# A change to a kernel

A Trainium2 kernel in raw Bass. Each change is traced through the code before it is run; then its result is given, and at the end why.

## The kernel

This version passes the check below. Parts that the changes do not touch are left out, as marked.

~~~python
from contextlib import ExitStack
import numpy as np
import concourse.bass as bass
from concourse import mybir
F32 = mybir.dt.float32
BF16 = mybir.dt.bfloat16
ALU = mybir.AluOpType
ACT = mybir.ActivationFunctionType
AX = mybir.AxisListType
ds = bass.ds
P = 128
B, L, D = 64, 32, 256
S = 257
NH, HD = 16, 16
T = B * L
NT = T // P
BT = P // L
DC = D // P
KC = 2
SW = S + 1
HG = 4
NG = NH // HG
LN_EPS = 1e-5
MH, MP = 32, 64
MG, MN = 8, 64
HPG = MH // MG
TAPS = 4
D_IN = MH * MP
CONV = D_IN + 2 * MG * MN
D_PROJ = D_IN + CONV + MH
CH = D_IN // P
CB = MG * MN // P
CC = CONV // P
RMS_EPS = 1e-5
LOG_CUT, LOG_TOP = 40.0, 80.0
LOG_INF = 88.722839
LOG_FLOOR = -200.0
QSCALE = float(HD) ** -0.5
def wait(eng, sem, value):
    if not (isinstance(value, int) and value <= 0):
        eng.wait_ge(sem, value)
class Shared:
    def __init__(self, nc, ctx):
        def sb(name, shape, dt=F32):
            return ctx.enter_context(nc.sbuf_tensor(name, shape, dt))
# ... lines 46 to 52 left out
        self.in_w = ctx.enter_context(nc.semaphore("in_mixer_w"))
def const_masks(pool, sh, qmask, omask, made):
    n = 0
    def done(ins):
        nonlocal n
        n += 1
        ins.then_inc(made, 1)
        pool.wait_ge(made, n)
    def select(t, pattern, base, mult, op=ALU.is_ge, fill=0.0):
        done(pool.affine_select(out=t, in_=t, compare_op=op, fill=fill, base=base,
                                pattern=pattern, channel_multiplier=mult))
    done(pool.memset(sh.ident[:, :], 0.0))
    select(sh.ident[:, :], [[-1, P]], 0, 1, ALU.not_equal, 1.0)
    later = sh.later[:, :].rearrange("p (b s) -> p b s", b=BT)
    done(pool.memset(sh.later[:, :], 1.0))
    select(later, [[-L, BT], [-1, L]], -1, 1)
    select(later, [[L, BT], [0, L]], L - 1, -1)
    causal = sh.causal[:, :].rearrange("p (b t) -> p b t", b=BT)
    done(pool.memset(sh.causal[:, :], 1.0))
    select(causal, [[L, BT], [1, L]], 0, -1)
    select(causal, [[-L, BT], [0, L]], 0, 1)
    done(pool.memset(qmask[:, :], 1.0))
    select(qmask[:, :], [[-HD, 8]], 0, 1)
# ... lines 76 to 81 left out
N_MASKS = 14
def query_phase(nc, a, sh, at):
    with ExitStack() as ctx:
        def sb(name, shape, dt=F32):
            return ctx.enter_context(nc.sbuf_tensor(name, shape, dt))
        def sem(name):
            return ctx.enter_context(nc.semaphore(name))
# ... lines 89 to 102 left out
        pT = ctx.enter_context(nc.psum_tensor("q_pT", [P, 2, 512], F32))
        pQ = ctx.enter_context(nc.psum_tensor("q_pQ", [P, 2, 512], F32))
        pV = ctx.enter_context(nc.psum_tensor("q_pV", [P, 512], F32))
# ... lines 106 to 109 left out
        tailT_ps, tailT_ok, vtail_ps, vtail_ok, out_v, bqs_ok, x_ok = (
            sem(n) for n in ("tailT_ps", "tailT_ok", "vtail_ps", "vtail_ok", "out_v", "bqs_ok", "x_ok"))
        x_rows = a["x"].rearrange("(t b) l d -> t (b l) d", b=BT)
        with nc.Block() as block:
            @block.sync
            def _(sp):
                def load_x(t, b):
                    sp.dma_start(xin[:, b, :], x_rows[ds(t, 1), :, :].rearrange("a p d -> p (a d)")
                                 ).then_inc(in_x[b], 16)
                load_x(0, 0)
                load_x(1, 1)
                sp.dma_start(wq[:], a["wq"].rearrange("(c p) n -> p c n", p=P)).then_inc(in_w, 16)
                sp.dma_start(bq[:], a["bq"].rearrange("(c p) -> p c", p=P), allow_slow_non_contiguous=True).then_inc(in_w, 16)
                sp.dma_start(bo[:], a["bo"].partition_broadcast(P)).then_inc(in_w, 16)
                sp.dma_start(tail_rows[:], a["ctx"][:, S - 1, :]).then_inc(in_tail, 16)
                sp.dma_start(at.wk[:], a["wk"].rearrange("(c p) n -> p c n", p=P)).then_inc(in_v, 16)
                sp.dma_start(at.wv[:], a["wv"].rearrange("(c p) n -> p c n", p=P)).then_inc(in_v, 16)
                sp.dma_start(at.wo[:], a["wo"].rearrange("(c p) n -> p c n", p=P)).then_inc(in_v, 16)
                sp.dma_start(at.bk[:], a["bk"].rearrange("(c p) -> p c", p=P), allow_slow_non_contiguous=True).then_inc(in_v, 16)
                sp.dma_start(at.bv[:], a["bv"].partition_broadcast(P)).then_inc(in_v, 16)
                with sp.Fori(1, NT // 2) as i:
                    for b in range(2):
                        sp.wait_ge(x_ok, 2 * i + b - 1)
                        load_x(2 * i + b, b)
                sp.wait_ge(vtail_ok, 1)
                sp.dma_start(at.vtail_dram, vtail[:]).then_inc(out_v, 16)
                sp.wait_ge(out_v, 16)
            @block.gpsimd
            def _(pool):
                const_masks(pool, sh, at.qmask, at.omask, made)
            @block.scalar
            def _(act):
                act.wait_ge(in_w, 48)
                act.activation(bqs[:], bq[:], ACT.Copy, scale=QSCALE).then_inc(bqs_ok, 1)
                act.wait_ge(bqs_ok, 1)
                act.wait_ge(tailT_ps, 1)
                act.activation(at.tailT[:], pV[:, 0:DC * B].rearrange("p (c b) -> p c b", c=DC),
                               ACT.Copy).then_inc(tailT_ok, 1)
                def step(t, b):
                    act.wait_ge(var_ok, t + 1)
                    act.activation(std[:, b:b + 1], var[:, b:b + 1], ACT.Sqrt).then_inc(std_ok, 1)
                    act.wait_ge(xnT_ps, t + 1)
                    act.activation(xnT[:, b], pT[:, b, 0:D].rearrange("p (c n) -> p c n", c=DC),
                                   ACT.Copy).then_inc(xnT_ok, 1)
                    act.wait_ge(q_ps, t + 1)
                    for c in range(DC):
                        act.activation(at.qT[:, c, ds(t * P, P)], pQ[:, b, c * P:(c + 1) * P], ACT.Identity,
                                       bias=bqs[:, c:c + 1], scale=QSCALE).then_inc(q_ok, 1)
                with act.Fori(0, NT // 2) as i:
                    for b in range(2):
                        step(2 * i + b, b)
            @block.vector
            def _(dve):
                dve.wait_ge(made, N_MASKS)
                dve.tensor_reduce(sh.upto[:, :], sh.causal[:, :].rearrange("p (b t) -> p t b", b=BT),
                                  AX.X, ALU.add).then_inc(made_dve, 1)
                dve.memset(at.v[:, :, KC * D:], 0.0).then_inc(made_dve, 1)
                dve.wait_ge(in_w, 48)
                def tile(t, b):
                    k = 4 * t
                    dve.wait_ge(in_x[b], (t - b) * 8 + 16)
                    dve.bn_stats(stats[:, b, :], xin[:, b, :]).then_inc(small, 1)
                    dve.wait_ge(small, k + 1)
                    dve.tensor_tensor(sh.x[:, ds(t, 1), :].rearrange("p a d -> p (a d)"), xin[:, b, :], bo[:],
                                      ALU.add).then_inc(small, 1)
                    dve.bn_aggr(mv[:, b, :], stats[:, b, :]).then_inc(small, 1)
                    dve.wait_ge(small, k + 3)
                    dve.tensor_scalar(var[:, b:b + 1], mv[:, b, 1:2], LN_EPS, None, ALU.add).then_inc(var_ok, 1)
                    dve.wait_ge(std_ok, t + 1)
                    dve.reciprocal(rstd[:, b:b + 1], std[:, b:b + 1]).then_inc(small, 1)
                    dve.wait_ge(small, k + 4)
                    dve.tensor_scalar(xn[:, b, :], xin[:, b, :], mv[:, b, 0:1], rstd[:, b:b + 1],
                                      ALU.subtract, ALU.mult).then_inc(x_ok, 1)
                with dve.Fori(0, NT // 2) as i:
                    for b in range(2):
                        tile(2 * i + b, b)
                dve.wait_ge(vtail_ps, 1)
                dve.wait_ge(in_v, 80)
                dve.tensor_tensor(vtail[:], pV[0:B, 128:128 + D], at.bv[0:B, :], ALU.add).then_inc(vtail_ok, 1)
            @block.tensor
            def _(pe):
                pe.wait_ge(made, N_MASKS)
                pe.wait_ge(in_tail, 16)
                for c in range(DC):
                    ins = pe.transpose(pV[:, c * B:(c + 1) * B], tail_rows[:, c * P:(c + 1) * P],
                                       sh.ident[0:B, 0:B])
                ins.then_inc(tailT_ps, 1)
                pe.wait_ge(tailT_ok, 1)
                pe.wait_ge(in_v, 80)
                for c in range(DC):
                    ins = pe.matmul(pV[0:B, 128:128 + D], at.tailT[:, c, :], at.wv[:, c, :],
                                    start=(c == 0), stop=(c == DC - 1))
                ins.then_inc(vtail_ps, 1)
                pe.wait_ge(in_w, 48)
                def tile(t, b):
                    pe.wait_ge(x_ok, t + 1)
                    for c in range(DC):
                        ins = pe.transpose(pT[:, b, c * P:(c + 1) * P], xn[:, b, c * P:(c + 1) * P], sh.ident[:])
                    ins.then_inc(xnT_ps, 1)
                    pe.wait_ge(xnT_ok, t + 1)
                    for c in range(DC):
                        for e in range(DC):
                            ins = pe.matmul(pQ[:, b, c * P:(c + 1) * P], wq[:, e, c * P:(c + 1) * P],
                                            xnT[:, b, e, :], start=(e == 0), stop=(e == DC - 1))
                    ins.then_inc(q_ps, 1)
                with pe.Fori(0, NT // 2) as i:
                    for b in range(2):
                        tile(2 * i + b, b)
class Attention:
    def __init__(self, nc, ctx):
        def sb(name, shape, dt=F32):
            return ctx.enter_context(nc.sbuf_tensor(name, shape, dt))
        self.qT = sb("qT", [P, DC, T])
        self.wk = sb("wk", [P, DC, D])
        self.wv = sb("wv", [P, DC, D])
        self.wo = sb("wo", [P, DC, D])
        self.bk = sb("bk", [P, DC])
        self.bv = sb("bv", [P, D])
        self.tailT = sb("tailT", [P, DC, B])
        self.qmask = sb("qmask", [P, 8])
        self.omask = sb("omask", [P, D])
        self.v = sb("v", [P, 2, KC * D + 64])
        self.vtail_dram = nc.dram_tensor("vtail_dram", (B, D), F32).ap()
def attention_phase(nc, a, sh, at):
    with ExitStack() as ctx:
        def sb(name, shape, dt=F32):
            return ctx.enter_context(nc.sbuf_tensor(name, shape, dt))
        def ps(name):
            return ctx.enter_context(nc.psum_tensor(name, [P, 512], F32))
        def sem(name):
            return ctx.enter_context(nc.semaphore(name))
        NBUF = 4
        rows = sb("ctx_rows", [P, NBUF, KC * D])
        vtb = sb("vtb", [P, NBUF, D])
        ctxT = sb("ctxT", [P, 2, DC, SW])
        kT = sb("kT", [P, 2, DC, SW])
        qbd = sb("qbd", [P, 2, DC, 8 * L])
        prob = sb("prob", [P, 2, NG, SW])
        nmax = sb("nmax", [P, 2, NG])
        rsum = sb("rsum", [P, 2, NG])
        rinv = sb("rinv", [P, 2, NG])
        probT = sb("probT", [P, 2, 2, KC, P])
        tailpv = sb("tailpv", [P, 2, D])
        omr = sb("omr", [P, 2, D])
        oadd = sb("oadd", [P, 2, D])
        onrm = sb("onrm", [P, 2, D])
        oT = sb("oT", [P, DC, P])
        pX = [ps(f"a_pX{i}") for i in range(3)]
        pS = [ps(f"a_pS{i}") for i in range(2)]
        pP = ps("a_pP")
        pO = ps("a_pO")
        pY = ps("a_pY")
        in_rows = [sem(f"in_rows{i}") for i in range(NBUF)]
        in_vtb = [sem(f"in_vtb{i}") for i in range(NBUF)]
        (ctxT_ps, k_ps, v_ps, s_ps, pT_ps, o_ps, oT_ps, y_ps) = (sem("a_" + n) for n in (
            "ctxT_ps", "k_ps", "v_ps", "s_ps", "pT_ps", "o_ps", "oT_ps", "y_ps"))
        (ctxT_ok, k_ok, p_ok) = (sem("a_" + n) for n in ("ctxT_ok", "k_ok", "p_ok"))
        (tail_ok, v_ok, max_ok, pT_ok, rinv_ok, oadd_ok, onrm_ok, oT_ok, x1_ok) = (
            sem("a_" + n) for n in ("tail_ok", "v_ok", "max_ok", "pT_ok", "rinv_ok", "oadd_ok", "onrm_ok",
                                    "oT_ok", "x1_ok"))
        (qbd_ok, tailpv_ok, omr_ok) = (sem("a_" + n) for n in ("qbd_ok", "tailpv_ok", "omr_ok"))
        ctx_rows = a["ctx"][:, 0:KC * P, :].rearrange("b (p j) d -> b p (j d)", j=KC)
        def steps(eng, step, last):
            step(0, 0, 0)
            for j in range(1, BT + 1):
                step(j, j, 0)
            with eng.Fori(1, NT - 1) as t:
                for j in range(1, BT + 1):
                    step(t * BT + j, j, t)
            for j in range(1, BT):
                step((NT - 1) * BT + j, j, NT - 1)
            last()
        with nc.Block() as block:
            @block.sync
            def _(sp):
                def load(k, i):
                    sp.dma_start(rows[:, i, :], ctx_rows[ds(k, 1), :, :].rearrange("a p n -> p (a n)")
                                 ).then_inc(in_rows[i], 16)
                    sp.dma_start(vtb[:, i, :], at.vtail_dram[ds(k, 1), :].rearrange("a n -> (a n)")
                                 .partition_broadcast(P)).then_inc(in_vtb[i], 16)
                for i in range(NBUF):
                    load(i, i)
                sp.dma_start(sh.w_in[:], a["in_w"].rearrange("(c p) n -> p c n", p=P)).then_inc(sh.in_w, 16)
                sp.dma_start(sh.w_out[:], a["out_w"].rearrange("(j p) n -> p j n", p=P)).then_inc(sh.in_w, 16)
                with sp.Fori(1, B // NBUF) as t:
                    for i in range(NBUF):
                        sp.wait_ge(ctxT_ps, t * NBUF + i - NBUF + 1)
                        sp.wait_ge(tailpv_ok, t * NBUF + i - NBUF + 1)
                        load(t * NBUF + i, i)
            @block.gpsimd
            def _(pool):
                def spread_q(k, i):
                    for c in range(DC):
                        ins = pool.tensor_tensor(
                            qbd[:, i, c, :].rearrange("p (h l) -> p h l", h=8),
                            at.qT[:, c, ds(k * L, L)].unsqueeze(1).broadcast_to((P, 8, L)),
                            at.qmask[:, :].unsqueeze(2).broadcast_to((P, 8, L)), ALU.mult)
                    ins.then_inc(qbd_ok, 1)
                def tail_and_mask(k, i, r):
                    pool.wait_ge(in_vtb[r], (k - r) * 4 + 16)
                    pool.wait_ge(rinv_ok, k + 1)
                    pool.tensor_tensor(tailpv[:, i, :].rearrange("p (g d) -> p g d", g=NG),
                                       vtb[:, r, :].rearrange("p (g d) -> p g d", g=NG),
                                       prob[:, i, :, S - 1:S].broadcast_to((P, NG, D // NG)),
                                       ALU.mult).then_inc(tailpv_ok, 1)
                    pool.tensor_tensor(omr[:, i, :].rearrange("p (g d) -> p g d", g=NG),
                                       at.omask[:, :].rearrange("p (g d) -> p g d", g=NG),
                                       rinv[:, i, :].unsqueeze(2).broadcast_to((P, NG, D // NG)),
                                       ALU.mult).then_inc(omr_ok, 1)
                def step(k, j, t):
                    if not isinstance(k, int) or k > 0:
                        tail_and_mask(k - 1, (j - 1) % 2, (j - 1) % NBUF)
                    if not (isinstance(k, int) and k == B - 1):
                        pool.wait_ge(s_ps, 4 * k)
                        spread_q(k + 1, (j + 1) % 2)
                spread_q(0, 0)
                steps(pool, step, lambda: tail_and_mask(B - 1, 1, NBUF - 1))
            @block.scalar
            def _(act):
                def keys(k, i, c):
                    act.wait_ge(k_ps, 2 * k + c + 1)
                    act.activation(kT[:, i, c, 0:S], pX[1 + c][:, 0:S], ACT.Identity,
                                   bias=at.bk[:, c:c + 1]).then_inc(k_ok, 1)
                def ctx_t(k, i):
                    act.wait_ge(ctxT_ps, k + 1)
                    act.activation(ctxT[:, i, :, 0:KC * P],
                                   pX[0][:, :].rearrange("p (c s) -> p c s", c=DC), ACT.Copy
                                   ).then_inc(ctxT_ok, 1)
                def step(k, j, t):
                    more = not (isinstance(k, int) and k == B - 1)
                    if more:
                        ctx_t(k + 1, (j + 1) % 2)
                    if not isinstance(k, int) or k > 0:
                        wait(act, tailpv_ok, k - 1)
                    for g in range(NG):
                        act.wait_ge(max_ok, 4 * k + g + 1)
                        act.activation(prob[:, j % 2, g, 0:S], pS[g % 2][:, 0:S], ACT.Exp,
                                       bias=nmax[:, j % 2, g:g + 1],
                                       accum_out=rsum[:, j % 2, g:g + 1]).then_inc(p_ok, 1)
                        if more and g % 2 == 1:
                            keys(k + 1, (j + 1) % 2, g // 2)
                ctx_t(0, 0)
                keys(0, 0, 0)
                keys(0, 0, 1)
                steps(act, step, lambda: None)
            @block.vector
            def _(dve):
                def tail(k, i):
                    dve.tensor_copy(ctxT[:, i, :, S - 1:S], at.tailT[:, :, ds(k, 1)]).then_inc(tail_ok, 1)
                def values(k, i):
                    dve.wait_ge(v_ps, k + 1)
                    dve.tensor_tensor(at.v[:, i, 0:KC * D].rearrange("p (j n) -> p j n", j=KC),
                                      pX[0][:, :].rearrange("p (j n) -> p j n", j=KC),
                                      at.bv[:, :].unsqueeze(1).broadcast_to((P, KC, D)), ALU.add
                                      ).then_inc(v_ok, 1)
                def row_max(k, i, g):
                    dve.wait_ge(s_ps, 4 * k + g + 1)
                    dve.tensor_reduce(nmax[:, i, g:g + 1], pS[g % 2][:, 0:S], AX.X, ALU.max,
                                      negate=True).then_inc(max_ok, 1)
                def prob_t(k, h):
                    dve.wait_ge(pT_ps, 2 * k + h + 1)
                    dve.tensor_copy(probT[:, h].rearrange("p g j n -> p (g j n)"), pP[:, :]).then_inc(pT_ok, 1)
                def recip(k, i):
                    dve.wait_ge(p_ok, 4 * k + 4)
                    dve.reciprocal(rinv[:, i, :], rsum[:, i, :]).then_inc(rinv_ok, 1)
                def norm(k, i):
                    dve.wait_ge(o_ps, k + 1)
                    dve.wait_ge(tailpv_ok, k + 1)
                    dve.tensor_tensor(oadd[:, i, :].rearrange("p (g d) -> p g d", g=NG),
                                      pO[:, :].rearrange("p (g d) -> p g d", g=NG)[:, :, 0:D // NG],
                                      tailpv[:, i, :].rearrange("p (g d) -> p g d", g=NG),
                                      ALU.add).then_inc(oadd_ok, 1)
                    dve.wait_ge(omr_ok, k + 1)
                    dve.wait_ge(oadd_ok, k + 1)
                    dve.tensor_tensor(onrm[:, i, :], oadd[:, i, :], omr[:, i, :], ALU.mult).then_inc(onrm_ok, 1)
                def out_t(k, j, t):
                    dve.wait_ge(oT_ps, k + 1)
                    if j == 0:
                        wait(dve, y_ps, t)
                    dve.tensor_reduce(oT[:, :, j * L:(j + 1) * L],
                                      pY[:, 0:D].rearrange("p (c h l) -> p c l h", c=DC, h=HG),
                                      AX.X, ALU.add).then_inc(oT_ok, 1)
                    if j == BT - 1:
                        dve.wait_ge(y_ps, t + 1)
                        x = sh.x[:, ds(t, 1), :].rearrange("p a d -> p (a d)")
                        dve.tensor_tensor(x, x, pY[:, D:2 * D], ALU.add).then_inc(x1_ok, 1)
                def step(k, j, t):
                    first = isinstance(k, int) and k == 0
                    more = not (isinstance(k, int) and k == B - 1)
                    if more:
                        tail(k + 1, (j + 1) % 2)
                    if not first:
                        recip(k - 1, (j - 1) % 2)
                    for h in range(2):
                        row_max(k, j % 2, 2 * h)
                        row_max(k, j % 2, 2 * h + 1)
                        if not first:
                            prob_t(k - 1, h)
                    if not first:
                        norm(k - 1, (j - 1) % 2)
                    if more:
                        values(k + 1, (j + 1) % 2)
                    if not first:
                        out_t(k - 1, j - 1, t)
                tail(0, 0)
                values(0, 0)
                def last():
                    recip(B - 1, 1)
                    prob_t(B - 1, 0)
                    prob_t(B - 1, 1)
                    norm(B - 1, 1)
                    out_t(B - 1, BT - 1, NT - 1)
                steps(dve, step, last)
            @block.tensor
            def _(pe):
                def ctx_t(k, i, r):
                    pe.wait_ge(in_rows[r], (k - r) * 4 + 16)
                    wait(pe, v_ok, k)
                    for c in range(DC):
                        for s in range(KC):
                            ins = pe.transpose(pX[0][:, (c * KC + s) * P:(c * KC + s + 1) * P],
                                               rows[:, r, s * D + c * P:s * D + (c + 1) * P], sh.ident[:])
                    ins.then_inc(ctxT_ps, 1)
                def keys(k, i, c):
                    if c == 0:
                        pe.wait_ge(ctxT_ok, k + 1)
                        pe.wait_ge(tail_ok, k + 1)
                        wait(pe, k_ok, 2 * k)
                    for e in range(DC):
                        ins = pe.matmul(pX[1 + c][:, 0:S], at.wk[:, e, c * P:(c + 1) * P],
                                        ctxT[:, i, e, 0:S], start=(e == 0), stop=(e == DC - 1))
                    ins.then_inc(k_ps, 1)
                def values(k, i):
                    for s in range(KC):
                        for e in range(DC):
                            ins = pe.matmul(pX[0][:, s * D:(s + 1) * D], ctxT[:, i, e, s * P:(s + 1) * P],
                                            at.wv[:, e, :], start=(e == 0), stop=(e == DC - 1))
                    ins.then_inc(v_ps, 1)
                def scores(k, i, g):
                    if g == 0:
                        pe.wait_ge(qbd_ok, k + 1)
                    pe.wait_ge(k_ok, 2 * k + g // 2 + 1)
                    wait(pe, p_ok, 4 * k + g - 1)
                    pe.matmul(pS[g % 2][:, 0:S], qbd[:, i, g // 2, (g % 2) * P:(g % 2 + 1) * P],
                              kT[:, i, g // 2, 0:S], start=True, stop=True).then_inc(s_ps, 1)
                def prob_t(k, i, h):
                    pe.wait_ge(p_ok, 4 * k + 2 * h + 2)
                    wait(pe, pT_ok, 2 * k + h)
                    for g in range(2):
                        for s in range(KC):
                            ins = pe.transpose(pP[:, (g * KC + s) * P:(g * KC + s + 1) * P],
                                               prob[:, i, 2 * h + g, s * P:(s + 1) * P], sh.ident[:])
                    ins.then_inc(pT_ps, 1)
                def pv(k, i, g):
                    if g == 0:
                        wait(pe, oadd_ok, k)
                        pe.wait_ge(v_ok, k + 1)
                    pe.wait_ge(pT_ok, 2 * k + g // 2 + 1)
                    for s in range(KC):
                        ins = pe.matmul(pO[:, g * P:(g + 1) * P], probT[:, g // 2, g % 2, s, :],
                                        at.v[:, i, s * D + g * 64:s * D + g * 64 + P],
                                        start=(s == 0), stop=(s == KC - 1))
                    if g == NG - 1:
                        ins.then_inc(o_ps, 1)
                def out_t(k, i, j, t):
                    pe.wait_ge(onrm_ok, k + 1)
                    wait(pe, oT_ok, k)
                    if j == 0:
                        wait(pe, x1_ok, t)
                    for c in range(DC):
                        ins = pe.transpose(pY[:, c * P:(c + 1) * P], onrm[:, i, c * P:(c + 1) * P], sh.ident[:])
                    ins.then_inc(oT_ps, 1)
                    if j == BT - 1:
                        pe.wait_ge(oT_ok, k + 1)
                        for c in range(DC):
                            ins = pe.matmul(pY[:, D:2 * D], oT[:, c, :], at.wo[:, c, :],
                                            start=(c == 0), stop=(c == DC - 1))
                        ins.then_inc(y_ps, 1)
                def step(k, j, t):
                    first = isinstance(k, int) and k == 0
                    more = not (isinstance(k, int) and k == B - 1)
                    i, p = j % 2, (j - 1) % 2
                    for h in range(2):
                        scores(k, i, 2 * h)
                        if more and h == 0:
                            ctx_t(k + 1, (j + 1) % 2, (j + 1) % NBUF)
                        scores(k, i, 2 * h + 1)
                        if not first:
                            prob_t(k - 1, p, h)
                        if more:
                            keys(k + 1, (j + 1) % 2, h)
                        if not first:
                            pv(k - 1, p, 2 * h)
                            pv(k - 1, p, 2 * h + 1)
                    if more:
                        values(k + 1, (j + 1) % 2)
                    if not first:
                        out_t(k - 1, p, j - 1, t)
                ctx_t(0, 0, 0)
                keys(0, 0, 0)
                keys(0, 0, 1)
                values(0, 0)
                def last():
                    p = 1
                    for h in range(2):
                        prob_t(B - 1, p, h)
                        pv(B - 1, p, 2 * h)
                        pv(B - 1, p, 2 * h + 1)
                    out_t(B - 1, p, BT - 1, NT - 1)
                steps(pe, step, last)
class Chain:
    def __init__(self, eng, sem, per):
        self.eng, self.sem, self.per = eng, sem, per
    def begin(self, u, before=0):
        self.base, self.n = u * self.per + before, 0
    def __call__(self, ins):
        ins.then_inc(self.sem, 1)
        self.n += 1
    def settled(self, back=0):
        self.eng.wait_ge(self.sem, self.base + self.n - back)
    def end(self):
        assert self.n == self.per, (self.n, self.per)
def mamba_phase(nc, a, sh):
    NU = NT // 2
    W2 = 2 * P
    with ExitStack() as ctx:
        def sb(name, shape, dt=F32):
            return ctx.enter_context(nc.sbuf_tensor(name, shape, dt))
        def sem(name):
            return ctx.enter_context(nc.semaphore("m_" + name))
        norm_w = sb("norm_w", [P, DC])
        gate_w = sb("gate_w", [P, CH])
        conv_w = sb("conv_w", [P, CC, TAPS])
        conv_b = sb("conv_b", [P, CC])
        dskip = sb("dskip", [P, CH])
        dt_b = sb("dt_b", [P, MH])
        a_log = sb("a_log", [P, MH])
        a_over = sb("a_over", [P, MH])
        a_lo = sb("a_lo", [P, MH])
        a_hi = sb("a_hi", [P, MH])
        onecol = sb("onecol", [P, 2 * P])
        stats = sb("m_stats", [P, NT, 6])
        mv = sb("m_mv", [P, NT, 2])
        tmp = sb("m_tmp", [P, 2, NT])
        vv = sb("m_vv", [P, 2, NT])
        sd = sb("m_sd", [P, 2, NT])
        rs = sb("m_rs", [P, 2, NT])
        h = sb("m_h", [P, 2, D])
        xr = sb("m_xr", [P, 2, D])
        xrT = sb("m_xrT", [P, DC, W2])
        dtx = sb("dtx", [P, 2, MH])
        dtn = sb("dtn", [P, 2, MH])
        dtu = sb("dtu", [P, 2, MH])
        dtr = sb("dtr", [P, 2, MH])
        dtz = sb("dtz", [P, 2, MH])
        dtz2 = sb("dtz2", [P, 2, MH])
        dtp = sb("dtp", [P, 2, MH])
        dt = sb("dt", [P, 2, MH])
        la = sb("la", [P, 2, MH])
        r_ = sb("m_r", [P, 2, MH * L])
        dec = sb("dec", [P, 2, MH * L])
        xc = sb("xc", [P, CH + CB, W2])
        cpre = sb("cpre", [P, CB, W2])
        cz = sb("cz", [P, CB, 2, W2])
        gm = sb("gm", [P, 2, MG * P])
        sz = sb("sz", [P, CH, W2])
        s2 = sb("s2", [P, 2, MG, P])
        gv = sb("gv", [P, 2, MG])
        gsd = sb("gsd", [P, 2, MG])
        gr = sb("gr", [P, 2, MG])
        xt = sb("xt", [P, 2, 2, W2])
        wt = sb("wt", [P, 2, 2, HPG, P])
        gg = sb("gg", [P, 2, 2, W2])
        sq = sb("sq", [P, 2, 2, W2])
        pA = ctx.enter_context(nc.psum_tensor("m_pA", [P, 512], F32))
        pC = [ctx.enter_context(nc.psum_tensor(f"m_pC{i}", [P, 512], F32)) for i in range(2)]
        pZ = ctx.enter_context(nc.psum_tensor("m_pZ", [P, 512], F32))
        pM = ctx.enter_context(nc.psum_tensor("m_pM", [P, 1024], F32))
        pT = [ctx.enter_context(nc.psum_tensor(f"m_pT{i}", [P, 512], F32)) for i in range(2)]
        pO = (pT[0][:, :], pT[1][:, :], pM[:, 0:512], pM[:, 512:1024])
        (in_p, one_ok, w_ok, a_split, a_own, aexp_ok, a_ok) = (
            sem(n) for n in ("in_p", "one_ok", "w_ok", "a_split", "a_own", "aexp_ok", "a_ok"))
        (own, vv_ok, xr_ok, nabs_ok, la_ok, taps_ok, gm_ok, wv_ok, yadd_ok, gv_ok, gr_ok, acc_ok) = (
            sem(n) for n in ("own", "vv_ok", "xr_ok", "nabs_ok", "la_ok", "taps_ok", "gm_ok", "wv_ok",
                             "yadd_ok", "gv_ok", "gr_ok", "acc_ok"))
        (sd_ok, xrT_ok, dtu_ok, dec_e, tap0_ok, silu_ok, z_ok, xt_ok, sq_ok, gsd_ok) = (
            sem(n) for n in ("sd_ok", "xrT_ok", "dtu_ok", "dec_e", "tap0_ok", "silu_ok", "z_ok", "xt_ok",
                             "sq_ok", "gsd_ok"))
        (r_ok, dec_ok, wp_ok, gate_ok, s2_ok) = (sem(n) for n in ("r_ok", "dec_ok", "wp_ok", "gate_ok", "s2_ok"))
        (xrT_ps, dt_ps, m_ps, conv_ps, z_ps, g_ps, xt_ps, y_ps, ss_ps, o_ps) = (
            sem(n) for n in ("xrT_ps", "dt_ps", "m_ps", "conv_ps", "z_ps", "g_ps", "xt_ps", "y_ps", "ss_ps",
                             "o_ps"))
        FREE = 1
        NPAR = 7 + 1
        NCP = CC // 2
        AHEAD = 2 * CB // 2
        NS = MG // 2
        OWN = 23 + (TAPS - 2) * CC
        def pair(s):
            return MG + s if s < AHEAD else s - AHEAD
        def conv_out(j):
            return xc[:, j, :] if j < CH + CB else cpre[:, j - CH - CB, :]
        def weights(eng, g, q):
            return eng.tensor_tensor(
                wt[:, g % 2, q, :, :].rearrange("p h (b t) -> p h b t", b=BT),
                gm[:, q, g * P:(g + 1) * P].rearrange("p (b t) -> p b t", b=BT).unsqueeze(1)
                .broadcast_to((P, HPG, BT, L)),
                dec[:, q, HPG * g * L:HPG * (g + 1) * L].rearrange("p (h t) -> p h t", h=HPG).unsqueeze(2)
                .broadcast_to((P, HPG, BT, L)), ALU.mult)
        def passes(body):
            def run(eng):
                with eng.Fori(0, NU - 1) as u:
                    body(u, True)
                body(NU - 1, False)
            return run
        with nc.Block() as block:
            @block.sync
            def _(sp):
                with nc.allow_non_contiguous_dma(reason="a few small parameters"):
                    sp.dma_start(norm_w[:], a["norm_w"].rearrange("(c p) -> p c", p=P)).then_inc(in_p, 16)
                    sp.dma_start(gate_w[:], a["gate_w"].rearrange("(j p) -> p j", p=P)).then_inc(in_p, 16)
                    sp.dma_start(conv_w[:], a["conv_w"].rearrange("(j p) k -> p j k", p=P)).then_inc(in_p, 16)
                    sp.dma_start(conv_b[:], a["conv_b"].rearrange("(j p) -> p j", p=P)).then_inc(in_p, 16)
                    for i in range(2):
                        sp.dma_start(dskip[i * MP:(i + 1) * MP, :],
                                     a["D"].rearrange("(j i) -> i j", i=2)[i, :].partition_broadcast(MP)
                                     ).then_inc(in_p, 16)
                    sp.dma_start(dt_b[:], a["dt_bias"].partition_broadcast(P)).then_inc(in_p, 16)
                    sp.dma_start(a_log[:], a["A_log"].partition_broadcast(P)).then_inc(in_p, 16)
            @block.gpsimd
            def _(pool):
                pool.memset(cz[:], 0.0).then_inc(one_ok, 1)
                pool.memset(onecol[:, :], 0.0).then_inc(one_ok, 1)
                pool.wait_ge(one_ok, 2)
                pool.memset(onecol[:, P - 1:P], 1.0).then_inc(one_ok, 1)
                pool.wait_ge(in_p, 16 * NPAR)
                pool.wait_ge(sh.in_w, 32)
                pool.tensor_tensor(sh.w_out[:], sh.w_out[:], gate_w[:, :].unsqueeze(2).broadcast_to((P, CH, D)),
                                   ALU.mult).then_inc(w_ok, 1)
                def group_weights(u, g):
                    if g >= 2:
                        pool.wait_ge(y_ps, MG * u + g - 1)
                    weights(pool, g, 1).then_inc(wp_ok, 1)
                def gate(u, g):
                    pool.wait_ge(yadd_ok, FREE + 2 * (MG * u + g + 1))
                    pool.wait_ge(z_ok, FREE + MG * u + g + 1)
                    z = sz[:, 2 * g:2 * g + 2, :]
                    pool.tensor_tensor(z, gg[:, g % 2, :, :], z, ALU.mult).then_inc(gate_ok, 1)
                def pair_sum(u, g):
                    pool.wait_ge(sq_ok, MG * u + g + 1)
                    v = sq[:, g % 2, :, :].rearrange("p e (q n) -> p e q n", q=2)
                    pool.tensor_tensor(s2[:, :, g, :], v[:, 0, :, :], v[:, 1, :, :], ALU.add).then_inc(s2_ok, 1)
                def body(u, more):
                    for q in range(2):
                        if q == 0:
                            pool.wait_ge(la_ok, u + 1)
                        pool.tensor_tensor(r_[:, q, :].rearrange("p (h t) -> p h t", h=MH),
                                           la[:, q, :].unsqueeze(2).broadcast_to((P, MH, L)),
                                           sh.upto[:, :].unsqueeze(1).broadcast_to((P, MH, L)),
                                           ALU.mult).then_inc(r_ok, 1)
                    for q in range(2):
                        pool.wait_ge(dec_e, 2 * u + q + 1)
                        d = dec[:, q, :].rearrange("p (h t) -> p h t", h=MH)
                        pool.tensor_tensor(d, d, dt[:, q, :].unsqueeze(2).broadcast_to((P, MH, L)),
                                           ALU.mult).then_inc(dec_ok, 1)
                    pool.wait_ge(dec_ok, 2 * u + 2)
                    pool.wait_ge(gm_ok, 2 * u + 2)
                    group_weights(u, 0)
                    group_weights(u, 1)
                    for g in range(MG):
                        gate(u, g)
                        if g + 2 < MG:
                            group_weights(u, g + 2)
                        if g >= 1:
                            pair_sum(u, g - 1)
                    pair_sum(u, MG - 1)
                passes(body)(pool)
            @block.scalar
            def _(act):
# ... lines 689 to 705 left out
                def silu(u, s):
                    act.wait_ge(taps_ok, CC * u + 2 * s + 2)
                    j = 2 * pair(s)
                    if j < CH + CB:
                        ins = act.activation(xc[:, j:j + 2, :], xc[:, j:j + 2, :], ACT.Silu)
                    else:
                        k = j - CH - CB
                        for g in range(2):
# ... lines 714 to 716 left out
                def silu_z(u, g):
                    act.wait_ge(z_ps, MG * u + g + 1)
                    act.activation(sz[:, 2 * g:2 * g + 2, :].rearrange("p j n -> p (j n)"), pZ[:, :],
                                   ACT.Silu).then_inc(z_ok, 1)
                def tokens_t(u):
                    act.wait_ge(xrT_ps, u + 1)
                    for c in range(DC):
                        act.activation(xrT[:, c, :], pA[:, c * W2:(c + 1) * W2], ACT.Copy,
                                       scale=norm_w[:, c:c + 1]).then_inc(xrT_ok, 1)
                def dt_exp(u):
                    act.wait_ge(nabs_ok, u + 1)
                    act.activation(dtu[:], dtn[:], ACT.Exp).then_inc(dtu_ok, 1)
                def dec_exp(u, q):
                    act.wait_ge(m_ps, 2 * u + q + 1)
                    act.activation(dec[:, q, :], pM[:, :], ACT.Exp).then_inc(dec_e, 1)
# ... lines 732 to 737 left out
                def square(u, g):
                    act.wait_ge(gate_ok, MG * u + g + 1)
                    if g >= 2:
                        act.wait_ge(s2_ok, MG * u + g - 1)
                    act.activation(sq[:, g % 2, :, :], sz[:, 2 * g:2 * g + 2, :], ACT.Square).then_inc(sq_ok, 1)
                def gate_sqrt(u):
                    act.wait_ge(gv_ok, FREE + u + 1)
                    act.activation(gsd[:], gv[:], ACT.Sqrt).then_inc(gsd_ok, 1)
# ... lines 746 to 795 left out
            def _(dve):
# ... lines 797 to 874 left out
                def taps(u, s):
                    dve.wait_ge(tap0_ok, CC * u + 2 * s + 2)
                    for k in range(1, TAPS):
                        for i in range(2):
# ... lines 879 to 881 left out
                            if k > 1:
                                own_.settled(back=1 if i == 0 or k < TAPS - 1 else 0)
                            ins = stt(out, new, conv_w[:, j, TAPS - 1 - k:TAPS - k], out, ALU.mult, ALU.add)
                            if k < TAPS - 1:
                                own_(ins)
                            else:
                                ins.then_inc(taps_ok, 1)
                def masked(u, q):
                    dve.wait_ge(g_ps, 2 * u + q + 1)
                    tt(gm[:, q, :].rearrange("p (g n) -> p g n", g=MG),
                       pM[:, :].rearrange("p (g n) -> p g n", g=MG),
                       sh.causal[:, :].unsqueeze(1).broadcast_to((P, MG, P)), ALU.mult).then_inc(gm_ok, 1)
                def group_weights(u, g):
                    if g == 0:
                        dve.wait_ge(gm_ok, 2 * u + 2)
                        dve.wait_ge(dec_ok, 2 * u + 2)
                    weights(dve, g, 0).then_inc(wv_ok, 1)
# ... lines 899 to 921 left out
                def body(u, more):
# ... lines 923 to 931 left out
                    for k in range(4, MG):
                        taps(u, AHEAD + k)
                        skip_add(u, k - 4)
                        group_weights(u, k - 2)
                        if k == 6 and more:
                            norms(u + 1)
                    skip_add(u, 4)
# ... lines 939 to 973 left out
            def _(pe):
                pe.wait_ge(sh.in_w, 32)
                def project(out, col):
                    for c in range(DC):
                        ins = pe.matmul(out, sh.w_in[:, c, col:col + P], xrT[:, c, :],
                                        start=(c == 0), stop=(c == DC - 1))
                    return ins
                def conv(u, s):
                    wait(pe, taps_ok, CC * u + 2 * s - 2)
                    for i in range(2):
                        ins = project(pC[s % 2][:, i * W2:(i + 1) * W2], D_IN + (2 * pair(s) + i) * P)
                    ins.then_inc(conv_ps, 1)
                def gate(u, g):
                    pe.wait_ge(z_ok, FREE + MG * u + g)
                    for i in range(2):
                        ins = project(pZ[:, i * W2:(i + 1) * W2], (2 * g + i) * P)
                    ins.then_inc(z_ps, 1)
                def decays(u, q):
                    pe.wait_ge(r_ok, 2 * u + q + 1)
                    if q == 0:
                        pe.wait_ge(acc_ok, FREE + 2 * MG * u)
                    else:
                        pe.wait_ge(dec_e, 2 * u + 1)
                    for i in range(2):
# ... lines 998 to 1000 left out
                def products(u, q):
                    if q == 0:
                        pe.wait_ge(silu_ok, NCP * u + AHEAD)
                        pe.wait_ge(dec_e, 2 * u + 2)
                    else:
                        pe.wait_ge(gm_ok, 2 * u + 1)
                    tok = slice(q * P, (q + 1) * P)
# ... lines 1008 to 1020 left out
                def scan(u, g):
# ... lines 1022 to 1024 left out
                    if g < 2:
                        pe.wait_ge(gm_ok, 2 * u + 2)
                    else:
                        pe.wait_ge(yadd_ok, FREE + 2 * (MG * u + g - 1))
                    for q in range(2):
# ... lines 1030 to 1046 left out
                def out(u, q, i):
# ... lines 1048 to 1050 left out
                    elif i < 2:
                        pe.wait_ge(xt_ok, MG * (u + 1))
                    else:
                        pe.wait_ge(yadd_ok, FREE + 2 * MG * (u + 1))
                    for g in (2 * i, 2 * i + 1):
# ... lines 1056 to 1060 left out
                def head_t(u):
                    pe.wait_ge(xr_ok, 2 * u + 2)
                    if not isinstance(u, int):
                        pe.wait_ge(gv_ok, FREE + u - 1)
                    for c in range(DC):
# ... lines 1066 to 1127 left out
FH = 4 * D
FC = FH // P
QB = 127.0
Q_EPS = 1e-5
ROUND = 1.5 * 2.0 ** 23
def ffn_phase(nc, a, sh):
    with ExitStack() as ctx:
        def sb(name, shape, dt=F32):
            return ctx.enter_context(nc.sbuf_tensor("f_" + name, shape, dt))
        def pt(name, shape, dt=F32):
            return ctx.enter_context(nc.psum_tensor("f_" + name, shape, dt))
        def sem(name):
            return ctx.enter_context(nc.semaphore("f_" + name))
# ... lines 1141 to 1187 left out
        wrow = (w1[:, :, :].rearrange("p j n -> p (j n)"), w2[:, :, :].rearrange("p c n -> p (c n)"))
        out_rows = a["out"].rearrange("(t b) l d -> t (b l) d", b=BT)
        OWN = 13
        def steps(eng, step):
            for t in range(3):
                step(t, t % 2)
            with eng.Fori(1, NT // 2 - 1) as i:
                step(2 * i + 1, 1)
                step(2 * i + 2, 0)
            step(NT - 1, 1)
        with nc.Block() as block:
            @block.sync
            def _(sp):
                sp.dma_start(w1[:], a["w1"].rearrange("(j p) n -> p j n", p=P)).then_inc(in_w, 16)
                sp.dma_start(w2[:], a["w2"].rearrange("(c p) n -> p c n", p=P)).then_inc(in_w, 16)
                sp.dma_start(b1[:], a["b1"].partition_broadcast(P)).then_inc(in_b, 16)
                sp.dma_start(b2[:], a["b2"].partition_broadcast(P)).then_inc(in_b, 16)
                def step(t, b):
                    sp.wait_ge(y_ok, t + 1)
                    sp.dma_start(out_rows[ds(t, 1), :, :].rearrange("a p d -> p (a d)"), y[:, b, :]
                                 ).then_inc(stored[b], 16)
                steps(sp, step)
                for b in range(2):
                    sp.wait_ge(stored[b], 16 * (NT // 2))
            @block.gpsimd
            def _(pool):
                pool.memset(ones[:, :], 1.0).then_inc(ones_ok, 1)
                pool.wait_ge(in_b, 32)
                def step(t, b):
                    wait(pool, y_ok, t - 1)
                    pool.tensor_tensor(xb[:, b, :], sh.x[:, ds(t, 1), :].rearrange("p a d -> p (a d)"), b2[:, :],
                                       ALU.add).then_inc(xb_ok, 1)
                steps(pool, step)
            @block.scalar
            def _(act):
                act.wait_ge(var_ok, 1)
                act.activation(sd[:, :], var[:, :], ACT.Sqrt).then_inc(sd_ok, 1)
                for i in range(4):
                    act.wait_ge(wT_ps, i + 1)
                    if i < 2:
                        dst = w1T[:, i, :]
                    else:
                        dst = w2T[:, 4 * (i - 2):4 * (i - 1), :].rearrange("p j n -> p (j n)")
                    act.activation(dst, pW[i % 2][:, :], ACT.Copy).then_inc(wT_ok, 1)
                def quant1_t(t):
                    act.wait_ge(q1T_ps, t + 1)
                    act.activation(q1T[:, :, :].rearrange("p c n -> p (c n)"), pT1[:, 0:D], ACT.Copy,
                                   bias=-ROUND).then_inc(q1T_ok, 1)
                def step(t, b):
                    act.wait_ge(h1_ok, t + 1)
                    act.activation(ge[:, b, :], h1[:, :], ACT.Gelu).then_inc(ge_ok, 1)
                    if not (isinstance(t, int) and t == NT - 1):
                        quant1_t(t + 1)
                    act.wait_ge(q2T_ps, t + 1)
                    act.activation(q2T[:, :, :].rearrange("p j n -> p (j n)"), pT2[:, :], ACT.Copy,
                                   bias=-ROUND).then_inc(q2T_ok, 1)
                quant1_t(0)
                steps(act, step)
            @block.vector
            def _(dve):
# ... lines 1248 to 1307 left out
                def step(t, b):
                    last = isinstance(t, int) and t == NT - 1
                    own_.begin(t, before=ahead)
                    dve.wait_ge(h_ps, t + 1)
                    wait(dve, ge_ok, t)
                    stt(h1[:, :], p1[:, :], so[:, 0, b:b + 1], b1[:, :], ALU.mult, ALU.add).then_inc(h1_ok, 1)
                    if not (isinstance(t, int) and t == 0):
                        final(t - 1, 1 - b)
                    if not last:
                        quant1(t + 1, 1 - b)
                    dve.wait_ge(ge_ok, t + 1)
                    wait(dve, q2T_ps, t)
                    quantise(q2[:, :], q2a[:, :], ge[:, b, :], 1, b).then_inc(q2_ok, 1)
                    if not last:
                        own_.end()
                own_.begin(0)
# ... lines 1324 to 1328 left out
            def _(pe):
                pe.wait_ge(ones_ok, 1)
                pe.wait_ge(wsum_ok, 2)
                pe.matmul(pT1[:, 0:2], ones[:, :], wsum[:, :], start=True, stop=True).then_inc(wsum_ps, 1)
                pe.wait_ge(id_ok, 1)
                for i in range(4):
                    if i % 2 == 0:
                        pe.wait_ge(tern_ok, i // 2 + 1)
                    if i >= 2:
                        pe.wait_ge(wT_ok, i - 1)
                    for n in range(FC):
                        if i < 2:
                            src = tern[:, 0, n * D + i * P:n * D + (i + 1) * P]
                        else:
                            src = tern[:, 1, (n % 2) * FH + (4 * (i - 2) + n // 2) * P:][:, 0:P]
                        ins = pe.transpose(pW[i % 2][:, n * P:(n + 1) * P], src, identb[:, :])
                    ins.then_inc(wT_ps, 1)
                pe.wait_ge(wT_ok, 4)
                def first(t):
                    pe.wait_ge(q1_ok, t + 1)
                    for c in range(DC):
                        ins = pe.transpose(pT1[:, c * P:(c + 1) * P], q1[:, c * P:(c + 1) * P], sh.ident[:, :])
                    ins.then_inc(q1T_ps, 1)
                    pe.wait_ge(q1T_ok, t + 1)
                    wait(pe, h1_ok, t)
                    for i in range(2):
                        for c in range(DC):
                            ins = pe.matmul(p1[:, i * 512:(i + 1) * 512], q1T[:, c, :],
                                            w1T[:, c, i * 512:(i + 1) * 512], start=(c == 0), stop=(c == DC - 1))
                    ins.then_inc(h_ps, 1)
                def step(t, b):
                    if not (isinstance(t, int) and t == NT - 1):
                        first(t + 1)
                    pe.wait_ge(q2_ok, t + 1)
                    for j in range(FC):
                        ins = pe.transpose(pT2[:, j * P:(j + 1) * P], q2[:, j * P:(j + 1) * P], sh.ident[:, :])
                    ins.then_inc(q2T_ps, 1)
                    pe.wait_ge(q2T_ok, t + 1)
                    wait(pe, y_ok, t)
                    for j in range(FC):
                        ins = pe.matmul(p2[:, 0:D], q2T[:, j, :], w2T[:, j, :], start=(j == 0), stop=(j == FC - 1))
                    ins.then_inc(y_ps, 1)
                first(0)
                steps(pe, step)
NAMES = {
# ... lines 1374 to 1393 left out
def kernel(**inputs):
# ... lines 1395 to 1398 left out
    for short, name in NAMES.items():
        v = np.ascontiguousarray(inputs[name])
        arrays["in_" + short] = v
        a[short] = nc.dram_tensor("in_" + short, v.shape, mybir.dt.from_np(v.dtype), kind="ExternalInput").ap()
    a["out"] = nc.dram_tensor("out_0", (B, L, D), F32, kind="ExternalOutput").ap()
# ... lines 1404 to 1406 left out
~~~

## The check

Each version is built for the chip and then run in the instruction-level simulator with its race detector on. The run must end, and the outputs must be finite and agree with the reference within bounds. A version can fail by a data race, a semaphore race, a deadlock, NaN or inf, wrong values, a read of memory that it has not written, or a refusal by the build. The simulator fills memory that was never written with NaN and refuses most reads of bytes that still belong to an earlier tile. The race detector takes semaphore waits and drains, with what follows from them, as order. Queue order serves between TensorE's matmuls and transposes, except in the row-tile case below; on another engine it does not order a compute instruction's write after an earlier compute instruction's read, whatever the distance. It also counts as data races, when nothing orders them, two engines on one PSUM bank and 32-partition quadrant, reads included; two matmuls from different row tiles of one tiling mode into one bank and quadrant; and two Pool instructions in which different Q7 cores both read or both write the same 16 partitions, the cores being counted from each operand's start partition. A wait on an engine's compute instruction covers its earlier compute instructions. Most reads of SBUF or PSUM bytes last written under another tensor's name are refused, padding included.

## Change 1, to the kernel above

~~~diff
--- before.py
+++ after.py
@@ -228,7 +228,7 @@
         self.tailT = sb("tailT", [P, DC, B])
         self.qmask = sb("qmask", [P, 8])
         self.omask = sb("omask", [P, D])
-        self.v = sb("v", [P, 2, KC * D + 64])
+        self.v = sb("v", [P, BT, KC * D + 64])
         self.vtail_dram = nc.dram_tensor("vtail_dram", (B, D), F32).ap()
 def attention_phase(nc, a, sh, at):
     with ExitStack() as ctx:
@@ -356,9 +356,9 @@
             def _(dve):
                 def tail(k, i):
                     dve.tensor_copy(ctxT[:, i, :, S - 1:S], at.tailT[:, :, ds(k, 1)]).then_inc(tail_ok, 1)
-                def values(k, i):
+                def values(k, vi):
                     dve.wait_ge(v_ps, k + 1)
-                    dve.tensor_tensor(at.v[:, i, 0:KC * D].rearrange("p (j n) -> p j n", j=KC),
+                    dve.tensor_tensor(at.v[:, vi, 0:KC * D].rearrange("p (j n) -> p j n", j=KC),
                                       pX[0][:, :].rearrange("p (j n) -> p j n", j=KC),
                                       at.bv[:, :].unsqueeze(1).broadcast_to((P, KC, D)), ALU.add
                                       ).then_inc(v_ok, 1)
@@ -403,17 +403,18 @@
                     for h in range(2):
                         row_max(k, j % 2, 2 * h)
                         row_max(k, j % 2, 2 * h + 1)
+                        if h == 0 and (j > 1 or not isinstance(t, int) or t > 0):
+                            out_t(k - 2, (j - 2) % BT, t if j > 1 else t - 1)
                         if not first:
                             prob_t(k - 1, h)
+                    if more:
+                        values(k + 1, (j + 1) % BT)
                     if not first:
                         norm(k - 1, (j - 1) % 2)
-                    if more:
-                        values(k + 1, (j + 1) % 2)
-                    if not first:
-                        out_t(k - 1, j - 1, t)
                 tail(0, 0)
                 values(0, 0)
                 def last():
+                    out_t(B - 2, BT - 2, NT - 1)
                     recip(B - 1, 1)
                     prob_t(B - 1, 0)
                     prob_t(B - 1, 1)
@@ -460,14 +461,14 @@
                             ins = pe.transpose(pP[:, (g * KC + s) * P:(g * KC + s + 1) * P],
                                                prob[:, i, 2 * h + g, s * P:(s + 1) * P], sh.ident[:])
                     ins.then_inc(pT_ps, 1)
-                def pv(k, i, g):
+                def pv(k, i, vi, g):
                     if g == 0:
                         wait(pe, oadd_ok, k)
                         pe.wait_ge(v_ok, k + 1)
                     pe.wait_ge(pT_ok, 2 * k + g // 2 + 1)
                     for s in range(KC):
                         ins = pe.matmul(pO[:, g * P:(g + 1) * P], probT[:, g // 2, g % 2, s, :],
-                                        at.v[:, i, s * D + g * 64:s * D + g * 64 + P],
+                                        at.v[:, vi, s * D + g * 64:s * D + g * 64 + P],
                                         start=(s == 0), stop=(s == KC - 1))
                     if g == NG - 1:
                         ins.then_inc(o_ps, 1)
@@ -494,27 +495,28 @@
                         if more and h == 0:
                             ctx_t(k + 1, (j + 1) % 2, (j + 1) % NBUF)
                         scores(k, i, 2 * h + 1)
+                        if h == 0 and (j > 1 or not isinstance(t, int) or t > 0):
+                            out_t(k - 2, i, (j - 2) % BT, t if j > 1 else t - 1)
                         if not first:
                             prob_t(k - 1, p, h)
                         if more:
                             keys(k + 1, (j + 1) % 2, h)
+                            if h == 1:
+                                values(k + 1, (j + 1) % 2)
                         if not first:
-                            pv(k - 1, p, 2 * h)
-                            pv(k - 1, p, 2 * h + 1)
-                    if more:
-                        values(k + 1, (j + 1) % 2)
-                    if not first:
-                        out_t(k - 1, p, j - 1, t)
+                            pv(k - 1, p, (j - 1) % BT, 2 * h)
+                            pv(k - 1, p, (j - 1) % BT, 2 * h + 1)
                 ctx_t(0, 0, 0)
                 keys(0, 0, 0)
                 keys(0, 0, 1)
                 values(0, 0)
                 def last():
                     p = 1
+                    out_t(B - 2, 0, BT - 2, NT - 1)
                     for h in range(2):
                         prob_t(B - 1, p, h)
-                        pv(B - 1, p, 2 * h)
-                        pv(B - 1, p, 2 * h + 1)
+                        pv(B - 1, p, BT - 1, 2 * h)
+                        pv(B - 1, p, BT - 1, 2 * h + 1)
                     out_t(B - 1, p, BT - 1, NT - 1)
                 steps(pe, step, last)
 class Chain:
~~~

### Trace

1. The diff in order.
- `self.v` goes from 2 to BT = 4 slots of 576 floats, adding 4608 bytes per partition.
- DVE `values(k, vi)` writes `at.v[:, vi, ...]`.
- DVE `step`: `out_t(k - 2, (j - 2) % BT, ...)` now follows the first two `row_max`; `values(k + 1, (j + 1) % BT)` precedes `norm(k - 1)`; the old `out_t(k - 1, ...)` goes.
- DVE `last` gains `out_t(B - 2, BT - 2, NT - 1)`.
- PE `pv` takes a slot `vi`.
- PE `step`: `out_t(k - 2, i, ...)` comes after `scores(k, i, 1)`; `values(k + 1)` comes right after `keys(k + 1, ., 1)`, before `pv(k-1, 2)`; the old `out_t` goes.
- PE `last` gains `out_t(B - 2, 0, BT - 2, NT - 1)`, and `pv` uses slot 3.

2. Space. Attention tensors are about 46 KB, `at` grows from about 30 to 34 KB, and the shared `x`, `w_in`, `w_out` and masks are about 76 KB where their shapes can be inferred (the Shared allocations are left out). That is near 157 KB against roughly 208 KiB usable per partition. Whether `at` lives into the mamba phase is in left-out lines. Mamba's about 114 KB plus 76 KB plus the old 30 KB would already exceed the usable size, so the passing version cannot hold it there.

3. Are slots 2 and 3 fully initialised? `pv` g=3, s=1 reads columns 256+192 = 448 to 576, which includes the pad 512..576. `dve.memset(at.v[:, :, KC * D:], 0.0)` spans every slot, so the pad is written under the same name. Columns 0..512 come from `values`, and `wait_ge(v_ok, k + 1)` stands before `pv`.

4. Slot numbers. `steps` calls k = t·4 + j, so k mod 4 = j mod 4.
- k=0: DVE writes values(1) to slot 1.
- k=4 (j=4, t=0): values(5) goes to slot 5%4 = 1; pv(3) reads slot 3.
- t=7, j=1, k=29: values(30) goes to slot 2; pv(28) reads slot 0.
- last: pv(63) reads slot 3, written in step 62 (j=2) with (2+1)%4 = 3.

These agree everywhere.

5. Which `out_t` calls happen? j=0 and (j=1, t=0) are excluded. k=2 gives out_t(0, 0, 0); k=4 gives out_t(2, 2, 0). Loop t=1, j=1, k=5 gives out_t(3, 3, 0), and j=2 gives out_t(4, 0, 1). k=61 gives out_t(59, 3, 14); k=63 gives out_t(61, 1, 15). `last` adds 62 (index 2) and 63 (index 3). Each of 0..63 occurs once, on both engines. `onrm[:, i]` with i = j%2 equals (k-2)%2, and for 62 it is 0, so the parity holds. The row index `ds(t - 1, 1)` runs 0..13 in the loop.

6. Can DVE `values(k+1)` overwrite a slot still being read? The previous occupant is values(k-3), read by pv(k-3). In step k-1 DVE passed `wait_ge(o_ps, k-1)` in norm(k-2), which follows pv(k-2, 3), and hence pv(k-3). With two slots the occupant would be pv(k-1), unfinished here. The four slots close that.

7. Bank `pX[0]`. PE values(k+1) comes after keys(k+1,0), which waited `ctxT_ok` k+2, so ACT's read has finished. DVE reads it after `v_ps` k+2. PE ctx_t(k+2) waits `v_ok` k+2, after that read. The bank passes from engine to engine under a wait each time.

8. ctxT. PE values(k+1) reads ctxT[(k+1)%2]. ACT refills that buffer with ctx_t(k+3) after `ctxT_ps` k+4, which PE increments later. DVE tail(k+1) in step k overwrites a column last read by keys(k-1). DVE passed `v_ps` for values(k) in step k-1, and PE issued that after keys(k-1). A wait on an engine's compute instruction covers its earlier compute instructions.

9. onrm and oadd. norm(k-1) writes onrm[(k-1)%2], last read by PE out_t(k-3). DVE waited `oT_ps` k-2 in step k-1 and k-1 in step k, both before norm(k-1). For oadd, the earlier reader is DVE's own multiply in norm(k-3), and queue order alone is not enough. PE out_t(k-3) waited `onrm_ok` k-2 and then raised the `oT_ps` that DVE waited on, so the chain orders it.

10. tailpv, omr and rinv. Pool's tail_and_mask(k-1) waits `rinv_ok` k. recip(k-1) still follows norm(k-2) on DVE, which covers norm(k-3)'s reads of the same parity. recip(k-1) overwrites rinv read by Pool for k-3, and norm(k-2) waited `omr_ok` k-1.

11. pY and oT. PE out_t(k-2) waits `oT_ok` k-2, so DVE has read out_t(k-3)'s data. At index 0 it also waits `x1_ok` t. At index 3 PE waits `oT_ok` k-1 before the output matmul, and DVE waits `y_ps` before reading columns D..2D. At index 0 DVE waits `y_ps` t before rewriting oT. With t-1 at j=1, k=5, the DVE waits y_ps ≥ 1, the first increment.

12. pO, pP and probT. pv(k-1,0) waits `oadd_ok` k-1, so norm(k-2) has read pO. PE prob_t still waits `pT_ok`. DVE prob_t(k-1,h) overwrites probT read by pv(k-2), and norm(k-2) already waited `o_ps` k-1.

13. Could the new order lock up? In step k PE out_t(k-2) needs norm(k-2), at the end of DVE step k-1. That norm needs pv(k-2,3), and the DVE values(k) before it needs PE values(k), both in PE step k-1. The index-3 case makes PE wait for DVE's reduction in step k. DVE gets there after row_max(k,0) and row_max(k,1), needing scores(k,0) and scores(k,1), which PE issued before out_t. DVE prob_t(k-1,0) needs PE's prob_t, issued after out_t on both sides.

14. Second half of the step. pv(k-1,2) needs `pT_ok` 2k, from DVE prob_t(k-1,1), which needs scores(k,3) and PE prob_t(k-1,1), all earlier in PE's queue. PE values(k+1) needs nothing from DVE beyond keys' waits. ACT exp(k,2) is behind ACT keys(k+1,0), whose PE part depends on exp(k,1) at most. No cycle appears.

15. Ends. Step 0: DVE values(1) meets PE values(1) inside the h=1 branch. Step 63: `more` is false, so neither side has values. In `last` both start with out_t(62): PE waits onrm_ok 63, given by norm(62) in step 63; oT_ok 62 came from out_t(61). Then 63 follows, with y_ps reaching 16.

16. Weighing. Indices, counts and waits match throughout. The riskiest new access is DVE `values(k+1)` writing `at.v` before `norm(k-1)` waits; norm(k-2)'s `dve.wait_ge(o_ps, k + 1)` together with the fourfold slots closes it. The forecast is a pass, with small residual doubt over left-out allocation lines.

Verdict before the run: it passes the check (chance of passing: 93 in 100).

### Result

The version passed the check.

## Why change 1 passed

A near version failed with a data race:

~~~text
RaceCondition: Single-core race (core 0)
WRITE(v) without proper synchronization with prior op READ(v) which is PE instruction #157, but this WRITE is only synchronized with PE instructions through #156.
Prior Instruction I-1335 :  PE Matmult wait:S[a_pT_ok]>=2 out=[dt.float32@a_pO_set+256:[[512, 128], [1, 128]]] in=[dt.float32@v_set+128:[[1152, 128], [1, 128]], dt.float32@probT_set+512:[[1024, 128], [1, 128]]] start_tensor_calc=True stop_tensor_calc=False tile_size=(128, 128) tile_position=(0, 0) 
[cut]
~~~

From that version to this one:

~~~diff
--- before.py
+++ after.py
@@ -229,5 +229,5 @@
         self.qmask = sb("qmask", [P, 8])
         self.omask = sb("omask", [P, D])
-        self.v = sb("v", [P, 2, KC * D + 64])
+        self.v = sb("v", [P, BT, KC * D + 64])
         self.vtail_dram = nc.dram_tensor("vtail_dram", (B, D), F32).ap()
 def attention_phase(nc, a, sh, at):
@@ -357,7 +357,7 @@
                 def tail(k, i):
                     dve.tensor_copy(ctxT[:, i, :, S - 1:S], at.tailT[:, :, ds(k, 1)]).then_inc(tail_ok, 1)
-                def values(k, i):
+                def values(k, vi):
                     dve.wait_ge(v_ps, k + 1)
-                    dve.tensor_tensor(at.v[:, i, 0:KC * D].rearrange("p (j n) -> p j n", j=KC),
+                    dve.tensor_tensor(at.v[:, vi, 0:KC * D].rearrange("p (j n) -> p j n", j=KC),
                                       pX[0][:, :].rearrange("p (j n) -> p j n", j=KC),
                                       at.bv[:, :].unsqueeze(1).broadcast_to((P, KC, D)), ALU.add
@@ -409,5 +409,5 @@
                             prob_t(k - 1, h)
                     if more:
-                        values(k + 1, (j + 1) % 2)
+                        values(k + 1, (j + 1) % BT)
                     if not first:
                         norm(k - 1, (j - 1) % 2)
@@ -462,5 +462,5 @@
                                                prob[:, i, 2 * h + g, s * P:(s + 1) * P], sh.ident[:])
                     ins.then_inc(pT_ps, 1)
-                def pv(k, i, g):
+                def pv(k, i, vi, g):
                     if g == 0:
                         wait(pe, oadd_ok, k)
@@ -469,5 +469,5 @@
                     for s in range(KC):
                         ins = pe.matmul(pO[:, g * P:(g + 1) * P], probT[:, g // 2, g % 2, s, :],
-                                        at.v[:, i, s * D + g * 64:s * D + g * 64 + P],
+                                        at.v[:, vi, s * D + g * 64:s * D + g * 64 + P],
                                         start=(s == 0), stop=(s == KC - 1))
                     if g == NG - 1:
@@ -505,6 +505,6 @@
                                 values(k + 1, (j + 1) % 2)
                         if not first:
-                            pv(k - 1, p, 2 * h)
-                            pv(k - 1, p, 2 * h + 1)
+                            pv(k - 1, p, (j - 1) % BT, 2 * h)
+                            pv(k - 1, p, (j - 1) % BT, 2 * h + 1)
                 ctx_t(0, 0, 0)
                 keys(0, 0, 0)
@@ -516,6 +516,6 @@
                     for h in range(2):
                         prob_t(B - 1, p, h)
-                        pv(B - 1, p, 2 * h)
-                        pv(B - 1, p, 2 * h + 1)
+                        pv(B - 1, p, BT - 1, 2 * h)
+                        pv(B - 1, p, BT - 1, 2 * h + 1)
                     out_t(B - 1, p, BT - 1, NT - 1)
                 steps(pe, step, last)
~~~

The tightest place is DVE `values(k + 1, (j + 1) % BT)`, which now runs before `norm(k - 1)` and so before that norm's `o_ps` wait. The write itself waits only `v_ps` at k+2. On PE, `values(k + 1)` stands after `keys(k + 1, ., 1)` and ahead of `pv(k - 1, ., ., 2)`, so this wait does not cover the second half of pv(k-1).

The near version had two slots. In step 1 it wrote values(2) into slot 0, while pv(0) was still to read slot 0. The message's read fits exactly: `v_set+128` is slot 0 with g=2, s=0, the output is `a_pO_set+256`, and the wait is `a_pT_ok` >= 2. It is PE #157, and the write was ordered only through #156. The message does not name the write, but values(2) is the likely one.

With `self.v` at BT slots, values(k+1) replaces values(k-3). All reads in pv(k-3) precede PE values(k+1) in the queue, and norm(k-2) has also waited `o_ps` at k-1. PE reads `(j - 1) % BT`, and k mod 4 equals j mod 4, so writer and reader agree. The memset of `at.v[:, :, KC * D:]` covers the new pads. The deciding rule, from the check, is that a wait on an engine's compute instruction covers its earlier compute instructions, not later ones.

On a chip. No chip run of this version is shown, and a pass in the simulator leaves that open.

The trace in hindsight. The forecast was right. Step 6 decided it: it put the former occupant at values(k-3), and it named pv(k-1) as the reader that two slots would leave exposed, which is the read in the near version's message. Steps 3 and 4 closed the pad and the slot numbers.

The pass settles the doubts about space, lockup and the `out_t` indices for this build and simulator. Step 2 rested partly on left-out allocations in Shared and on the unseen lifetime of `at`, and its sum is an inference.

To carry over. When a buffer's write is moved ahead of the wait that covered its last reader, find what the remaining wait covers in the reader's queue, then count whether the slots put that reader before it. Check too that writer, reader and pad initialisation all use the new slot count.
